# A change to a kernel

A Trainium2 kernel in raw Bass for eight cores. Each change is traced through the code before it is run; then its result is given, and at the end why.

## The inputs

The reference program's inputs, by name, type and shape, before any split over the cores:

~~~text
dense_ctx: float32 [1024, 16]
ids: int32 [1024, 32]
tbl_0: float32 [125000, 64]
tbl_1: float32 [1000, 64]
tbl_2: float32 [125000, 64]
tbl_3: float32 [12500, 64]
tbl_4: float32 [125000, 64]
tbl_5: float32 [12500, 64]
tbl_6: float32 [1250, 64]
tbl_7: float32 [1000, 64]
tbl_8: float32 [12500, 64]
tbl_9: float32 [1000, 64]
tbl_10: float32 [12500, 64]
tbl_11: float32 [1000, 64]
tbl_12: float32 [12500, 64]
tbl_13: float32 [1250, 64]
tbl_14: float32 [1250, 64]
tbl_15: float32 [12500, 64]
tbl_16: float32 [12500, 64]
tbl_17: float32 [1000, 64]
tbl_18: float32 [12500, 64]
tbl_19: float32 [1250, 64]
tbl_20: float32 [1250, 64]
tbl_21: float32 [1000, 64]
tbl_22: float32 [1250, 64]
tbl_23: float32 [1250, 64]
tbl_24: float32 [1250, 64]
tbl_25: float32 [1250, 64]
tbl_26: float32 [1000, 64]
tbl_27: float32 [1000, 64]
tbl_28: float32 [1000, 64]
tbl_29: float32 [1000, 64]
tbl_30: float32 [1000, 64]
tbl_31: float32 [1000, 64]
W_top1: float32 [512, 512]
b_top1: float32 [512]
W_top2: float32 [512, 256]
b_top2: float32 [256]
W_top3: float32 [256, 1]
L0_rec_W: float32 [496, 64, 64]
~~~

## The kernel

This version passes the check below.

~~~python
from contextlib import ExitStack
import concourse.bass as bass
from concourse import mybir
FP32 = mybir.dt.float32
INT32 = mybir.dt.int32
ALU = mybir.AluOpType
ACT = mybir.ActivationFunctionType
AXIS = mybir.AxisListType
CORES = 8
BATCH, FIELDS, DIM, DENSE = 1024, 32, 64, 16
HID1, HID2 = 512, 256
PART = 128
ROWS = BATCH // CORES
PAIRS = FIELDS * (FIELDS - 1) // 2
FEATURES = PAIRS + DENSE
KT = FEATURES // PART
O1 = HID1 // PART
O2 = HID2 // PART
BANK = 512
BANK_PAIRS = BANK // DIM
BLOCKS = FIELDS // 2
assert ROWS == PART and FEATURES == KT * PART
PAUSED, PAUSE = 22, 470
RING = 3
PROD_RING = 8
MOVED_BLOCK = 8
FOLD_BLOCK = 5
FOLD_WIDTHS = (DIM // 2, DIM // 4)
SUM_LAG = {False: 1, True: 4}
WARM = 2
W_FIRST, W_CHUNK = (6, 14, 22, 22), 23
TURN_BANKS = 2
GATHER_BOUND = 6
TURN_AHEAD = 2
Z_LAG = 6
def act_share(block):
    return 1 if block >= 10 else 3 if block > FOLD_BLOCK else 2
def pair_row(i, j):
    return i * (2 * FIELDS - i - 1) // 2 + j - i - 1
class Step:
    def __init__(self, block, j, count, pieces, banks, fields):
        self.block, self.j, self.count, self.pieces, self.banks, self.fields = block, j, count, pieces, banks, fields
        self.near = fields is not None
        self.fold = not self.near and block <= FOLD_BLOCK and not (block == 0 and j + 2 * BANK_PAIRS > FIELDS)
        self.act = count if self.near else min(act_share(block), count if count > 2 else count // 2)
        self.places = []
    def column(self, bank, k):
        if self.near:
            i = self.fields[k] - 1
            return pair_row(i, i + 1)
        return pair_row(2 * self.block + bank, self.j) + k
    def columns(self):
        return [self.column(b, k) for b in range(self.banks) for k in range(self.count)]
def near_step(block, blocks):
    fields = [2 * m + 1 for m in sorted(blocks)]
    return Step(block, None, len(fields), [(0, 0, f - 1, f, 1) for f in fields], 1, fields)
def plan():
    steps = []
    for m in reversed(range(BLOCKS)):
        if m == 0:
            steps.append(near_step(0, (0, 1)))
        for n, j in enumerate(range(2 * m + 2, FIELDS, BANK_PAIRS)):
            count = min(BANK_PAIRS, FIELDS - j)
            half = 1 if m == MOVED_BLOCK and n == 0 else 0
            steps.append(Step(m, j, count, [(0, half, 2 * m, j, count), (1, 1, 2 * m + 1, j, count)], 2, None))
        if m == MOVED_BLOCK:
            steps.append(near_step(m, range(MOVED_BLOCK, BLOCKS)))
        if m == 2:
            steps.append(near_step(m, range(2, MOVED_BLOCK)))
    halves = ([], [])
    for step in steps:
        for bank, half, i, j, count in step.pieces:
            step.places.append(len(halves[half]))
            halves[half].extend(pair_row(i, j + k) for k in range(count))
    assert len(halves[0]) == len(halves[1]) == PAIRS // 2
    assert sorted(halves[0] + halves[1]) == list(range(PAIRS))
    return halves, steps
HALVES, STEPS = plan()
HALF_PAIRS = PAIRS // 2
NSTEPS = len(STEPS)
FOLDS = [s for s, step in enumerate(STEPS) if step.fold]
DVE_SUMS = [s for s, step in enumerate(STEPS) if step.act < step.count]
def first_step(m):
    return next(s for s, step in enumerate(STEPS) if step.block == m)
def last_step_of_tile(k):
    return max(s for s, step in enumerate(STEPS) if any(PART * k <= c < PART * (k + 1) for c in step.columns()))
def w_loads():
    ends, at = [], 0
    for n in W_FIRST:
        at += n
        ends.append(at)
    while at < HALF_PAIRS:
        at = min(at + W_CHUNK, HALF_PAIRS)
        ends.append(at)
    return list(zip([0] + ends, ends))
W_LOADS = w_loads()
def load_of(place):
    return next(n for n, (first, end) in enumerate(W_LOADS) if first <= place < end)
def transposes():
    uses = [(0, "x", BLOCKS - 1)]
    for m in reversed(range(BLOCKS - 1)):
        at = first_step(m)
        uses.append((at if m >= BLOCKS - GATHER_BOUND else at - TURN_AHEAD, "x", m))
    uses += [(min(last_step_of_tile(k) + Z_LAG, NSTEPS), "z", k) for k in range(1, KT)]
    uses.append((NSTEPS, "z", 0))
    return sorted(uses, key=lambda u: u[0])
TRANSPOSES = transposes()
FIELD_USE = {m: u for u, (_, what, m) in enumerate(TRANSPOSES) if what == "x"}
TILE_USE = {k: u for u, (_, what, k) in enumerate(TRANSPOSES) if what == "z"}
def build(nc, ids, dense, tables, W, W_top1, b_top1, W_top2, b_top2, W_top3, y):
    with ExitStack() as ctx:
        def sb(name, shape, dt=FP32):
            return ctx.enter_context(nc.sbuf_tensor(name, shape, dt))
        def ps(name, shape):
            return ctx.enter_context(nc.psum_tensor(name, shape, FP32))
        def sem(name):
            return ctx.enter_context(nc.semaphore(name))
        ids_sb = sb("ids_sb", [PART, FIELDS], INT32)
        rows = sb("rows", [PART, FIELDS, DIM])
        x_stat = sb("x_stat", [PART, BLOCKS, ROWS])
        x_moved = sb("x_moved", [PART, ROWS])
        w = sb("w", [PART, HALF_PAIRS * DIM])
        prod = sb("prod", [PART, PROD_RING, 2, BANK_PAIRS, DIM])
        z = sb("z", [PART, FEATURES])
        zT = sb("zT", [PART, KT, ROWS])
        h1T = sb("h1T", [PART, O1, ROWS])
        h2T = sb("h2T", [PART, O2, ROWS])
        w1 = sb("w1", [PART, KT, HID1])
        w2 = sb("w2", [PART, O1, HID2])
        w3 = sb("w3", [PART, O2])
        b1 = sb("b1", [PART, O1])
        b2 = sb("b2", [PART, O2])
        ident = sb("ident", [PART, PART])
        y_sb = sb("y_sb", [1, ROWS])
        pause = sb("pause", [PART, PAUSED, PAUSE])
        left = ps("left", [PART, RING, 2, BANK_PAIRS, DIM])
        turned = ps("turned", [PART, TURN_BANKS, BANK // ROWS, ROWS])
        h1_slot, h2_slot = NSTEPS % RING, (NSTEPS + 1) % RING
        h1_acc = left[:, h1_slot, :, :, :].rearrange("p h n e -> p h (n e)")
        h2_acc = left[:, h2_slot, :, :, :].rearrange("p h n e -> p h (n e)")
        y_bank = TILE_USE[0] % TURN_BANKS
        y_acc = turned[0:1, 1 - y_bank, 0, :]
        ids_in = sem("ids_in")
        fields_in = [sem(f"fields_in{m}") for m in range(BLOCKS)]
        w_in = [sem(f"w_in{n}") for n in range(len(W_LOADS))]
        w1_in, w2_in, w3_in = sem("w1_in"), sem("w2_in"), sem("w3_in")
        dense_in, b1_in, b2_in = sem("dense_in"), sem("b1_in"), sem("b2_in")
        ident_zeroed, ident_made = sem("ident_zeroed"), sem("ident_made")
        turned_ready, turned_copied = sem("turned_ready"), sem("turned_copied")
        left_ready, prod_ready = sem("left_ready"), sem("prod_ready")
        halved, folded = sem("halved"), sem("folded")
        act_summed, dve_summed = sem("act_summed"), sem("dve_summed")
        h1_ready, h1_relu, h2_ready = sem("h1_ready"), sem("h1_relu"), sem("h2_ready")
        h2_relu = [sem(f"h2_relu{t}") for t in range(O2)]
        y_added, y_ready, y_out = sem("y_added"), sem("y_ready"), sem("y_out")
        def dve_sums(s):
            return sum(t <= s for t in DVE_SUMS)
        block = ctx.enter_context(nc.Block())
        @block.sync
        def _(sp):
            sp.dma_start(ids_sb[:, :], ids).then_inc(ids_in, 16)
            for n, (first, end) in enumerate(W_LOADS):
                cols = slice(DIM * first, DIM * end)
                sp.dma_start(w[:, cols], W[:, cols]).then_inc(w_in[n], 16)
            sp.dma_start(w1[:, :, :], W_top1.rearrange("(k p) n -> p k n", p=PART)).then_inc(w1_in, 16)
            sp.dma_start(w2[:, :, :], W_top2.rearrange("(k p) n -> p k n", p=PART)).then_inc(w2_in, 16)
            sp.wait_ge(y_ready, 1)
            sp.dma_start(y.rearrange("b a -> a b"), y_sb[:, :]).then_inc(y_out, 16)
            sp.wait_ge(y_out, 16)
        @block.gpsimd
        def _(pool):
            nc.gpsimd.memset(ident[:, :], 0.0).then_inc(ident_zeroed, 1)
            pool.wait_ge(ident_zeroed, 1)
            nc.gpsimd.affine_select(out=ident[:, :], in_=ident[:, :], compare_op=ALU.not_equal, fill=1.0,
                                    base=0, pattern=[[-1, PART]], channel_multiplier=1).then_inc(ident_made, 1)
            pool.wait_ge(ids_in, 16)
            for f in reversed(range(FIELDS)):
                if f < PAUSED:
                    nc.gpsimd.memset(pause[:, f, :], 0.0)
                nc.gpsimd.indirect_dma_start(
                    rows[:, f, :], None, tables[f][:, :],
                    bass.IndirectOffsetOnAxis(ap=ids_sb[:, f:f + 1], axis=0),
                ).then_inc(fields_in[f // 2], 16)
            for m in range(BLOCKS):
                pool.wait_ge(fields_in[m], 32)
            for s in FOLDS:
                pool.wait_ge(prod_ready, s + 1)
                terms = prod[:, s % PROD_RING, :, STEPS[s].act:STEPS[s].count, :]
                for n, width in enumerate(FOLD_WIDTHS):
                    if n:
                        pool.wait_ge(halved, FOLDS.index(s) + 1)
                    fold = nc.gpsimd.tensor_tensor(terms[:, :, :, 0:width], terms[:, :, :, 0:width],
                                                   terms[:, :, :, width:2 * width], ALU.add)
                    fold.then_inc(folded if width == FOLD_WIDTHS[-1] else halved, 1)
        @block.tensor
        def _(pe):
            def free_bank(u):
                if u >= TURN_BANKS:
                    pe.wait_ge(turned_copied, u - TURN_BANKS + 1)
            def turn_fields(m, u):
                pe.wait_ge(fields_in[m], 32)
                free_bank(u)
                nc.tensor.transpose(turned[:, u % TURN_BANKS, 0, :],
                                    rows[:, 2 * m:2 * m + 2, :].rearrange("p f d -> p (f d)"),
                                    ident[:, :]).then_inc(turned_ready, 1)
            def turn_tile(k, u):
                s = last_step_of_tile(k)
                pe.wait_ge(act_summed, s + 1)
                pe.wait_ge(dve_summed, dve_sums(s))
                if k == KT - 1:
                    pe.wait_ge(dense_in, 16)
                free_bank(u)
                nc.tensor.transpose(turned[:, u % TURN_BANKS, 0, :], z[:, PART * k:PART * k + PART],
                                    ident[:, :]).then_inc(turned_ready, 1)
            def add_tile(k):
                pe.wait_ge(turned_copied, TILE_USE[k] + 1)
                for o in range(O1):
                    at = ROWS * (o % 2)
                    last = nc.tensor.matmul(h1_acc[:, o // 2, at:at + ROWS], w1[:, k, PART * o:PART * o + PART],
                                            zT[:, k, :], start=(k == KT - 1 and o % 2 == 0), stop=(k == 0), skip_group_check=True)
                    if k == 0 and o % 2:
                        last.then_inc(h1_ready, 1)
            pe.wait_ge(ident_made, 1)
            loads_seen = set()
            for s, step in enumerate(STEPS):
                if s >= RING:
                    pe.wait_ge(prod_ready, s - RING + 1)
                for u, (at, what, which) in enumerate(TRANSPOSES):
                    if at == s:
                        (turn_fields if what == "x" else turn_tile)(which, u)
                if s == first_step(step.block):
                    pe.wait_ge(turned_copied, FIELD_USE[step.block] + 1)
                for n, ((bank, half, i, j, count), place) in enumerate(zip(step.pieces, step.places)):
                    for load in sorted({load_of(place), load_of(place + count - 1)} - loads_seen):
                        pe.wait_ge(w_in[load], 16)
                        loads_seen.add(load)
                    at = slice(DIM * half, DIM * half + DIM)
                    k = n if step.near else 0
                    x = x_stat[at, i // 2, :] if half == i % 2 else x_moved[at, :]
                    last = nc.tensor.matmul(left[:, s % RING, bank, k:k + count, :].rearrange("p n e -> p (n e)"),
                                            x, w[at, DIM * place:DIM * (place + count)], start=True, stop=True)
                last.then_inc(left_ready, 1)
            pe.wait_ge(prod_ready, NSTEPS - RING + 1)
            pe.wait_ge(w1_in, 16)
            for u, (at, what, which) in enumerate(TRANSPOSES):
                if at == NSTEPS and which:
                    turn_tile(which, u)
            for k in reversed(range(1, KT)):
                add_tile(k)
            pe.wait_ge(turned_copied, TILE_USE[0])
            for s in range(NSTEPS - 1 - WARM, NSTEPS - 1):
                pe.wait_ge(act_summed, s + 1)
                nc.tensor.matmul(turned[:, 1 - y_bank, :, :].rearrange("p n e -> p (n e)"), ident[:, :], w1[:, 0, :],
                                 start=True, stop=True)
            turn_tile(0, TILE_USE[0])
            add_tile(0)
            pe.wait_ge(prod_ready, NSTEPS - RING + 2)
            pe.wait_ge(w2_in, 16)
            for k in range(O1):
                pe.wait_ge(h1_relu, k + 1)
                for t in range(O2):
                    last = nc.tensor.matmul(h2_acc[:, t, 0:ROWS], w2[:, k, PART * t:PART * t + PART], h1T[:, k, :],
                                            start=(k == 0), stop=(k == O1 - 1))
                    if k == O1 - 1:
                        last.then_inc(h2_ready, 1)
            pe.wait_ge(w3_in, 16)
            pe.wait_ge(turned_copied, TILE_USE[0])
            for t in range(O2):
                pe.wait_ge(h2_relu[t], 1)
                last = nc.tensor.matmul(y_acc, w3[:, t:t + 1], h2T[:, t, :], start=(t == 0), stop=(t == O2 - 1))
            last.then_inc(y_added, 1)
        @block.vector
        def _(dve):
            def multiply(s):
                step = STEPS[s]
                dve.wait_ge(left_ready, s + 1)
                if s >= PROD_RING:
                    dve.wait_ge(act_summed, s - PROD_RING + 1)
                    if dve_sums(s - PROD_RING):
                        dve.wait_ge(dve_summed, dve_sums(s - PROD_RING))
                out = prod[:, s % PROD_RING, 0:step.banks, 0:step.count, :]
                factor = left[:, s % RING, 0:step.banks, 0:step.count, :]
                if step.near:
                    fields = rows[:, step.fields[0]:step.fields[-1] + 1:2, :]
                    nc.vector.tensor_tensor(out[:, 0, :, :], factor[:, 0, :, :], fields, ALU.mult).then_inc(prod_ready, 1)
                    return
                fields = rows[:, step.j:step.j + step.count, :].rearrange("p n e -> p (n e)")
                nc.vector.tensor_tensor(out.rearrange("p h n e -> p h (n e)"), factor.rearrange("p h n e -> p h (n e)"),
                                        fields.unsqueeze(1).broadcast_to([PART, 2, step.count * DIM]),
                                        ALU.mult).then_inc(prod_ready, 1)
            def sum_rest(s):
                step = STEPS[s]
                dve.wait_ge(prod_ready, s + 1)
                if step.fold:
                    dve.wait_ge(folded, FOLDS.index(s) + 1)
                n = step.count - step.act
                first, second = step.column(0, step.act), step.column(1, step.act)
                out = z[:, first:first + 2 * (second - first)].rearrange("p (h n) -> p h n", h=2)[:, :, 0:n]
                terms = prod[:, s % PROD_RING, :, step.act:step.count, 0:FOLD_WIDTHS[-1] if step.fold else DIM]
                nc.vector.tensor_reduce(out, terms, AXIS.X, ALU.add).then_inc(dve_summed, 1)
            summed = 0
            for s in range(NSTEPS):
                multiply(s)
                while summed < len(DVE_SUMS) and DVE_SUMS[summed] <= s - SUM_LAG[STEPS[DVE_SUMS[summed]].fold]:
                    sum_rest(DVE_SUMS[summed])
                    summed += 1
            for s in DVE_SUMS[summed:]:
                sum_rest(s)
            dve.wait_ge(h2_ready, 2)
            dve.wait_ge(b2_in, 16)
            nc.vector.tensor_scalar(h2T[:, 1, :], h2_acc[:, 1, 0:ROWS], b2[:, 1:2], 0.0, ALU.add, ALU.max).then_inc(h2_relu[1], 1)
            dve.wait_ge(y_added, 1)
            nc.vector.tensor_copy(y_sb[:, :], y_acc).then_inc(y_ready, 1)
        @block.scalar
        def _(act):
            act.dma_start(b1[:, :], b_top1).then_inc(b1_in, 16)
            act.dma_start(z[:, PAIRS:FEATURES], dense).then_inc(dense_in, 16)
            with nc.allow_non_contiguous_dma(reason="a bias and a column, 1 KB each"):
                act.dma_start(b2[:, :], b_top2.rearrange("(t p) -> p t", p=PART)).then_inc(b2_in, 16)
                act.dma_start(w3[:, :], W_top3.rearrange("(t p) a -> p (t a)", p=PART)).then_inc(w3_in, 16)
            def copy_turned(u):
                at, what, which = TRANSPOSES[u]
                act.wait_ge(turned_ready, u + 1)
                source = turned[:, u % TURN_BANKS, 0, :]
                if what == "z":
                    nc.scalar.copy(zT[:, which, :], source).then_inc(turned_copied, 1)
                    return
                if which == MOVED_BLOCK:
                    nc.scalar.copy(x_moved[DIM:PART, :], source[0:DIM, :])
                nc.scalar.copy(x_stat[:, which, :], source).then_inc(turned_copied, 1)
            def sum_first(s):
                step = STEPS[s]
                act.wait_ge(prod_ready, s + 1)
                for bank in range(step.banks):
                    for k in range(step.act):
                        terms = prod[:, s % PROD_RING, bank, k, :]
                        col = step.column(bank, k)
                        last = nc.scalar.activation(terms, terms, ACT.Copy, accum_out=z[:, col:col + 1])
                last.then_inc(act_summed, 1)
            done = 0
            for s in range(NSTEPS):
                while done < len(TRANSPOSES) and TRANSPOSES[done][0] <= s + 2 and TRANSPOSES[done][0] < NSTEPS:
                    copy_turned(done)
                    done += 1
                sum_first(s)
            for u in range(done, len(TRANSPOSES)):
                copy_turned(u)
            act.wait_ge(b1_in, 16)
            for o in range(O1):
                if o % 2 == 0:
                    act.wait_ge(h1_ready, o // 2 + 1)
                at = ROWS * (o % 2)
                nc.scalar.activation(h1T[:, o, :], h1_acc[:, o // 2, at:at + ROWS], ACT.Relu,
                                     bias=b1[:, o:o + 1]).then_inc(h1_relu, 1)
            act.wait_ge(b2_in, 16)
            act.wait_ge(h2_ready, 1)
            nc.scalar.activation(h2T[:, 0, :], h2_acc[:, 0, 0:ROWS], ACT.Relu, bias=b2[:, 0:1]).then_inc(h2_relu[0], 1)
def kernel(**inputs):
    import numpy as np
    import concourse.bacc as bacc
    from concourse.bass_utils import run_bass_kernel_spmd
    nc = bacc.Bacc("TRN2", target_bir_lowering=False, num_devices=CORES)
    W = np.asarray(inputs["L0_rec_W"])
    weights = {"W": np.ascontiguousarray(np.concatenate(
        [W[half].transpose(1, 0, 2).reshape(DIM, HALF_PAIRS * DIM) for half in HALVES]))}
    weights["b_top1"] = np.ascontiguousarray(np.asarray(inputs["b_top1"]).reshape(O1, PART).T)
    for name in [f"tbl_{f}" for f in range(FIELDS)] + ["W_top1", "W_top2", "b_top2", "W_top3"]:
        weights[name] = np.ascontiguousarray(inputs[name])
    batch = {name: np.asarray(inputs[name]) for name in ("ids", "dense_ctx")}
    in_maps = [{**{f"in_{n}": a for n, a in weights.items()},
                **{f"in_{n}": np.ascontiguousarray(a[ROWS * c:ROWS * (c + 1)]) for n, a in batch.items()}}
               for c in range(CORES)]
    ap = {name: nc.dram_tensor(name, a.shape, mybir.dt.from_np(a.dtype), kind="ExternalInput").ap()
          for name, a in in_maps[0].items()}
    y = nc.dram_tensor("out_y", (ROWS, 1), FP32, kind="ExternalOutput").ap()
    build(nc, ap["in_ids"], ap["in_dense_ctx"], [ap[f"in_tbl_{f}"] for f in range(FIELDS)], ap["in_W"],
          ap["in_W_top1"], ap["in_b_top1"], ap["in_W_top2"], ap["in_b_top2"], ap["in_W_top3"], y)
    r = run_bass_kernel_spmd(nc, in_maps, core_ids=list(range(CORES)))
    return np.concatenate([r.results[c]["out_y"] for c in range(CORES)])
~~~

## The check

Each version is built for the chip and then run in the instruction-level simulator with its race detector on. The run must end, and the outputs must be finite and agree with the reference within bounds. A version can fail by a data race, a semaphore race, a deadlock, NaN or inf, wrong values, a read of memory that it has not written, or a refusal by the build. The simulator fills memory that was never written with NaN and refuses most reads of bytes that still belong to an earlier tile.

## Change 1, to the kernel above

~~~diff
--- before.py
+++ after.py
@@ -20,7 +20,11 @@
 BANK_PAIRS = BANK // DIM
 BLOCKS = FIELDS // 2
 assert ROWS == PART and FEATURES == KT * PART
-PAUSED, PAUSE = 22, 470
+PICKED = 6
+CHUNK, CHUNKS = 8, 125
+SPLIT = 112
+HOT_RING = 3
+PAUSED, PAUSE = 16, 470
 RING = 3
 PROD_RING = 8
 MOVED_BLOCK = 8
@@ -33,6 +37,7 @@
 GATHER_BOUND = 6
 TURN_AHEAD = 2
 Z_LAG = 6
+FIRST_PICKED = FIELDS - PICKED
 def act_share(block):
     return 1 if block >= 10 else 3 if block > FOLD_BLOCK else 2
 def pair_row(i, j):
@@ -115,7 +120,12 @@
             return ctx.enter_context(nc.psum_tensor(name, shape, FP32))
         def sem(name):
             return ctx.enter_context(nc.semaphore(name))
+        assert all(tables[f].shape[0] == CHUNK * CHUNKS for f in range(FIRST_PICKED, FIELDS))
         ids_sb = sb("ids_sb", [PART, FIELDS], INT32)
+        ids_f = sb("ids_f", [PART, PICKED])
+        numbers = sb("numbers", [PART, CHUNK])
+        whole = sb("whole", [PART, PICKED, CHUNK, DIM])
+        hot = sb("hot", [PART, HOT_RING, CHUNK, ROWS])
         rows = sb("rows", [PART, FIELDS, DIM])
         x_stat = sb("x_stat", [PART, BLOCKS, ROWS])
         x_moved = sb("x_moved", [PART, ROWS])
@@ -140,8 +150,12 @@
         h2_acc = left[:, h2_slot, :, :, :].rearrange("p h n e -> p h (n e)")
         y_bank = TILE_USE[0] % TURN_BANKS
         y_acc = turned[0:1, 1 - y_bank, 0, :]
-        ids_in = sem("ids_in")
-        fields_in = [sem(f"fields_in{m}") for m in range(BLOCKS)]
+        spread = left[:, 2, :, :, :].rearrange("p h n e -> p (h n e)").rearrange("p (f b) -> p f b", b=ROWS)
+        found = left[:, 1, 0, :, :]
+        ids_in, ids_cast, numbers_made = sem("ids_in"), sem("ids_cast"), sem("numbers_made")
+        whole_in = [sem(f"whole_in{n}") for n in range(PICKED)]
+        spread_ready, hot_made, found_ready, picked = sem("spread_ready"), sem("hot_made"), sem("found_ready"), sem("picked")
+        fields_in = [sem(f"fields_in{m}") for m in range(FIRST_PICKED // 2)]
         w_in = [sem(f"w_in{n}") for n in range(len(W_LOADS))]
         w1_in, w2_in, w3_in = sem("w1_in"), sem("w2_in"), sem("w3_in")
         dense_in, b1_in, b2_in = sem("dense_in"), sem("b1_in"), sem("b2_in")
@@ -159,6 +173,10 @@
         @block.sync
         def _(sp):
             sp.dma_start(ids_sb[:, :], ids).then_inc(ids_in, 16)
+            for n in range(PICKED):
+                table = tables[FIELDS - 1 - n].rearrange("(r q) d -> r q d", q=CHUNK)
+                sp.dma_start(whole[0:SPLIT, n, :, :], table[0:SPLIT, :, :]).then_inc(whole_in[n], 16)
+                sp.dma_start(whole[SPLIT:CHUNKS, n, :, :], table[SPLIT:CHUNKS, :, :]).then_inc(whole_in[n], 16)
             for n, (first, end) in enumerate(W_LOADS):
                 cols = slice(DIM * first, DIM * end)
                 sp.dma_start(w[:, cols], W[:, cols]).then_inc(w_in[n], 16)
@@ -173,16 +191,16 @@
             pool.wait_ge(ident_zeroed, 1)
             nc.gpsimd.affine_select(out=ident[:, :], in_=ident[:, :], compare_op=ALU.not_equal, fill=1.0,
                                     base=0, pattern=[[-1, PART]], channel_multiplier=1).then_inc(ident_made, 1)
+            nc.gpsimd.iota(numbers[:, :], pattern=[[1, CHUNK]], base=0, channel_multiplier=CHUNK,
+                           allow_small_or_imprecise_dtypes=True).then_inc(numbers_made, 1)
             pool.wait_ge(ids_in, 16)
-            for f in reversed(range(FIELDS)):
+            for f in reversed(range(FIRST_PICKED)):
                 if f < PAUSED:
                     nc.gpsimd.memset(pause[:, f, :], 0.0)
                 nc.gpsimd.indirect_dma_start(
                     rows[:, f, :], None, tables[f][:, :],
                     bass.IndirectOffsetOnAxis(ap=ids_sb[:, f:f + 1], axis=0),
                 ).then_inc(fields_in[f // 2], 16)
-            for m in range(BLOCKS):
-                pool.wait_ge(fields_in[m], 32)
             for s in FOLDS:
                 pool.wait_ge(prod_ready, s + 1)
                 terms = prod[:, s % PROD_RING, :, STEPS[s].act:STEPS[s].count, :]
@@ -198,7 +216,10 @@
                 if u >= TURN_BANKS:
                     pe.wait_ge(turned_copied, u - TURN_BANKS + 1)
             def turn_fields(m, u):
-                pe.wait_ge(fields_in[m], 32)
+                if 2 * m >= FIRST_PICKED:
+                    pe.wait_ge(picked, BLOCKS - m)
+                else:
+                    pe.wait_ge(fields_in[m], 32)
                 free_bank(u)
                 nc.tensor.transpose(turned[:, u % TURN_BANKS, 0, :],
                                     rows[:, 2 * m:2 * m + 2, :].rearrange("p f d -> p (f d)"),
@@ -221,6 +242,18 @@
                     if k == 0 and o % 2:
                         last.then_inc(h1_ready, 1)
             pe.wait_ge(ident_made, 1)
+            pe.wait_ge(ids_cast, 1)
+            for n in range(PICKED):
+                nc.tensor.matmul(spread[0:CHUNKS, n, :], ids_f[:, PICKED - 1 - n:PICKED - n].broadcast_to([PART, CHUNKS]),
+                                 ident[:, :], start=True, stop=True).then_inc(spread_ready, 1)
+            for n in range(PICKED):
+                pe.wait_ge(hot_made, n + 1)
+                pe.wait_ge(whole_in[n], 32)
+                k = (n ^ 1) % BANK_PAIRS
+                for q in range(CHUNK):
+                    last = nc.tensor.matmul(found[:, k, :], hot[0:CHUNKS, n % HOT_RING, q, :], whole[0:CHUNKS, n, q, :],
+                                            start=(q == 0), stop=(q == CHUNK - 1), skip_group_check=True)
+                last.then_inc(found_ready, 1)
             loads_seen = set()
             for s, step in enumerate(STEPS):
                 if s >= RING:
@@ -298,6 +331,17 @@
                 out = z[:, first:first + 2 * (second - first)].rearrange("p (h n) -> p h n", h=2)[:, :, 0:n]
                 terms = prod[:, s % PROD_RING, :, step.act:step.count, 0:FOLD_WIDTHS[-1] if step.fold else DIM]
                 nc.vector.tensor_reduce(out, terms, AXIS.X, ALU.add).then_inc(dve_summed, 1)
+            dve.wait_ge(ids_in, 16)
+            nc.vector.tensor_copy(ids_f[:, :], ids_sb[:, FIRST_PICKED:FIELDS]).then_inc(ids_cast, 1)
+            dve.wait_ge(numbers_made, 1)
+            for n in range(PICKED):
+                dve.wait_ge(spread_ready, n + 1)
+                if n >= HOT_RING:
+                    dve.wait_ge(found_ready, n - HOT_RING + 1)
+                nc.vector.tensor_tensor(hot[0:CHUNKS, n % HOT_RING, :, :],
+                                        spread[0:CHUNKS, n, :].unsqueeze(1).broadcast_to([CHUNKS, CHUNK, ROWS]),
+                                        numbers[0:CHUNKS, :].unsqueeze(2).broadcast_to([CHUNKS, CHUNK, ROWS]),
+                                        ALU.is_equal).then_inc(hot_made, 1)
             summed = 0
             for s in range(NSTEPS):
                 multiply(s)
@@ -337,6 +381,10 @@
                         col = step.column(bank, k)
                         last = nc.scalar.activation(terms, terms, ACT.Copy, accum_out=z[:, col:col + 1])
                 last.then_inc(act_summed, 1)
+            for n in range(0, PICKED, 2):
+                f = FIELDS - 2 - n
+                act.wait_ge(found_ready, n + 2)
+                nc.scalar.copy(rows[:, f:f + 2, :], found[:, n:n + 2, :]).then_inc(picked, 1)
             done = 0
             for s in range(NSTEPS):
                 while done < len(TRANSPOSES) and TRANSPOSES[done][0] <= s + 2 and TRANSPOSES[done][0] < NSTEPS:
~~~

### Trace

1. Inventory, in the diff's order.
- Constants: `PICKED = 6`, `CHUNK, CHUNKS = 8, 125`, `SPLIT = 112`, `HOT_RING = 3`, `PAUSED` 22 to 16, `FIRST_PICKED = 26`.
- SBUF: new `ids_f`, `numbers`, `whole`, `hot`; smaller `pause`.
- PSUM views: `spread` on both banks of `left` slot 2, `found` on bank 0 of slot 1.
- Semaphores: `ids_cast`, `numbers_made`, six `whole_in`, `spread_ready`, `hot_made`, `found_ready`, `picked`; `fields_in` falls to 13.
- Sync: twelve loads of whole tables.
- Pool: an `iota`, gathers only for f < 26, waits on `fields_in` removed.
- PE: `turn_fields` waits on `picked` for m >= 13; spread and found matmuls added.
- DVE: a cast and six comparisons. ACT: three copies into `rows`.

2. Space. `whole` and `hot` take 12288 bytes per partition each, `pause` 30080, `w` 63488, `prod` 32768; with the rest the total is about 188.5 KB, against roughly 212992 usable bytes. PSUM has no new allocation: six banks of `left` and two of `turned`. Space closes.

3. Table loads. Row 8r+q of a 1000-row table lands in `whole[r, n, q, :]`. The two DMAs cover partitions 0..111 and 112..124, and each adds 16 to `whole_in[n]`; PE waits for 32, the sum of both, so no partial value is relied on. Partitions 125..127 are not written, and every reader uses `0:CHUNKS`.

4. Pool. The iota gives 8r+q in `numbers`, and DVE waits `numbers_made`. The gather loop runs f = 25..0; `fields_in[f // 2]` has indices 12..0, two increments of 16 each. `pause[:, f, :]` is used for f = 15..0, within 16. Do the removed Pool waits expose the folds? The folds touch only `prod` after `prod_ready`, and each gathered pair is still waited for by PE in `turn_fields` at 32.

5. Spread values. `ids_f` has columns for fields 26..31, and column 5-n is field 31-n, matching `tables[FIELDS - 1 - n]`. The matmul of the broadcast column with `ident` gives out[r, b] = id of row b, on 125 partitions. PE waits `ids_cast` and `ident_made`. `spread` places n = 0..3 at 512-byte pieces of bank 0 of slot 2, and n = 4, 5 in bank 1; each output stays in a bank.

6. One-hot and pick. `hot[r, q, b]` is 1 where the id equals 8r+q. Eight matmuls sum `hot` times `whole` into `found[:, k, :]`, [128, 64]. n = 0 (field 31) gives k = 1, n = 1 (field 30) gives k = 0; ACT at n = 0 copies `found[:, 0:2]` to rows 30:32. At n = 4, k = 5 is field 27 and k = 4 is field 26, copied to 26:28. The values are right. Ring reuse: n = 3 waits `found_ready` 1, n = 5 waits 3, so `hot` slots are safe. The one-source and two-source DVE operands have one PSUM input at most, which is legal.

7. Later reuse of the slots. Block 15 has no step, step 0 is block 14 and step 1 block 13. Step 0 waits `picked` 1 and 2 and writes slot 0. Step 1 turns block 13 and waits `picked` 3, so slot 1 is overwritten after ACT's last read of `found`. Slot 2 is overwritten at step 2, after `hot_made` 6. DVE's reads of `rows[:, 26:32]` are ordered through `picked`, PE and `left_ready`.

8. Deadlock check. PE issues all six spreads without waiting on DVE, DVE's n = 3 waits only for found group 0, and ACT's copies wait only on PE. No cycle appears.

9. Bank sharing in `spread`. Each matmul has `.then_inc(spread_ready, 1)`, and DVE starts n = 0 at `dve.wait_ge(spread_ready, n + 1)`, that is at 1. PE meanwhile goes on to n = 1, 2, 3 with no wait. Those writes land in bank 0 of slot 2, partitions 0..124, the bank and quadrants DVE is reading. Are they ordered? Nothing holds PE between the spreads, and DVE waits for 1, not for 4. The bytes differ, but the Trainium skill's PSUM page says a TensorE write and a VectorE read on one bank and quadrant at once collide even at disjoint columns, and that the hardware does not arbitrate. DVE's comparison covers 1024 elements, about a microsecond, while the next matmuls of 128 columns follow back to back, so overlap is expected. The same holds for n = 4 and 5 if DVE lagged less.

10. Bank sharing in `found`. ACT reads k = 0, 1 after `found_ready` 2, while PE may start group n = 2 in the same bank after `hot_made` 3; PE has no wait on `picked` there. This is a second unordered pair. The start flag clears bits, not data, so the values themselves survive in order-only terms.

11. Comparison with the older code: `h1_ready` rises only once both halves of a bank are finished, and `turned` alternates banks under `turned_copied`, so those accesses are separated by bank. The new ones are not.

12. Weighing. Values, ring counts, space and semaphores close. What remains is the unordered PE write against the DVE read in slot 2's bank 0, met first, then PE against ACT in `found`. Byte ranges are disjoint, so a detector that goes by bytes alone would let it through; one that goes by banks would report it. The forecast is a race through a PSUM bank conflict.

Verdict before the run: it fails with a data race (chance of passing: 40 in 100).

### Result

The version failed with a data race.

~~~text
PsumBankConflict: PSUM bank conflict (core 0): DVE READ(left) and the earlier PE WRITE(left) both use PSUM bank 4, partitions 0-31, and nothing orders them: the earlier instruction is PE instruction #4 and engine DVE is only synchronized with PE instructions through #1.
Prior Instruction I-268 :  PE Matmult out=[dt.float32@left_set+2432:[[3072, 125], [1, 128]]] in=[dt.float32@ident_set:[[128, 128], [1, 128]], dt.float32@ids_f_set+2:[[6, 128], [0, 125]]] start_tensor_calc=True stop_tensor_calc=True tile_size=(128, 128) tile_position=(0, 0)  update:S[spread_ready]++1
Current Instruction I-598 : DVE TensorTensor wait:S[spread_ready]>=1 out=[dt.float32@hot_set:[[3072, 125], [1, 1024]]] in=[dt.float32@left_set+2048:[[3072, 125], [0, 8], [1, 128]], dt.float32@numbers_set:[[8, 125], [1, 8], [0, 128]]] op=AluOpType.is_equal  update:S[hot_made]++1
~~~

## Trying a fix

Step 9 found this: DVE I-598 passes at `spread_ready` 1 while PE I-268, the second spread, writes bank 4. All six spreads must precede DVE's reads; PE never waits on DVE there. Step 10's `found` pair is the same slip; PE needs `picked`.

~~~diff
--- before.py
+++ after.py
@@ -249,4 +249,6 @@
             for n in range(PICKED):
                 pe.wait_ge(hot_made, n + 1)
+                if n >= 2:
+                    pe.wait_ge(picked, n // 2)
                 pe.wait_ge(whole_in[n], 32)
                 k = (n ^ 1) % BANK_PAIRS
@@ -336,5 +338,5 @@
             dve.wait_ge(numbers_made, 1)
             for n in range(PICKED):
-                dve.wait_ge(spread_ready, n + 1)
+                dve.wait_ge(spread_ready, PICKED)
                 if n >= HOT_RING:
                     dve.wait_ge(found_ready, n - HOT_RING + 1)
~~~

DVE reads banks 4 and 5 only after all six spreads. PE starts `found` group 2 after `picked` 1 and group 4 after `picked` 2, so ACT's copies have bank 2 alone. The new wait could deadlock, but copy n needs only `found_ready` n + 2, from groups PE has already issued. DVE's n = 3 still needs only group 0. No space is added. A hidden fault elsewhere is the remaining risk, and it looks small. Chance of passing: 88 in 100.

The patched version passed the check.

The pass confirms that nothing reported remains in either place; the `picked` wait was not tested alone, and the patched version was not run on a chip. It cures the fault. Two claims are wrong. "the second spread" is the fourth: `left_set+2432` is 2048 + 3·128, n = 3. "All six spreads must precede" asks too much: bank 4 holds four, so overlap with spreads 4 and 5 is given up, as is PE's overlap with ACT's copies.

## Why change 1 failed

The rule is the message's own: a DVE read and a PE write of one PSUM bank on the same partitions need an order, even at different columns. Before the change `left_ready` rose once per step, after the step's last matmul, and `prod_ready` held PE off that slot until DVE had read it.

On a chip the overlap would do harm: the Trainium skill's PSUM page says that a TensorE write against a VectorE read in one bank and quadrant raises `PSUM_COLLISION` and that colliding reads mostly return wrong data, disjoint columns included. The overlap itself was not run there.

The trace in hindsight. Step 9 decided it, but one of its sentences is false: "The same holds for n = 4 and 5 if DVE lagged less." At n = 4 DVE also waits for `found_ready` 2, which PE raises only after issuing all six spreads, and matmuls complete in order. Spread n = 5 is therefore finished. The exposed reads are n = 0, 1 and 2.

Step 8 holds in its finding of no cycle. Before its first spread PE does wait on DVE, through `ids_cast`, but the cast itself waits only for `ids_in`.

Step 12 left open whether the detector goes by bytes or banks; the result shows banks.

Step 10's second conflict, ACT reading `found` while PE writes the next pair, follows from the code but is in no message. The patched version closes it by holding PE on `picked`; `found` stays in one bank.

To carry over. When several matmuls write pieces of one PSUM bank and another engine starts on the first piece, check that its wait covers every write PE may still make in that bank and those quadrants, not just the columns read, or that PE waits for the read before it writes there again. Count other waits of the reader too, such as `found_ready` here, before calling a later pair unordered.
